# A change to a kernel

A Trainium2 kernel in raw Bass. Each change is traced through the code before it is run; then its result is given, and at the end why.

## The inputs

From the reference program:

~~~python
kernel_name = 'mk_decoder_preln_d2_seqx_r4_e1f229'
~~~

The reference program's inputs, by name, type and shape:

~~~text
x: float32 [8, 512, 256]
ctx_1024: float32 [8, 64, 256]
mask_Bx1xSxS2_bk1: bool [8, 1, 512, 64]
L0_attn_w_q: float32 [256, 1024]
L0_attn_w_k: float32 [256, 1024]
L0_attn_w_v: float32 [256, 1024]
L0_attn_w_proj: float32 [1024, 256]
L0_attn_b_proj: float32 [256]
L0_attn_ln_gamma: float32 [256]
L0_attn_ln_beta: float32 [256]
L0_xattn_Wq: float32 [256, 256]
L0_xattn_bq: float32 [256]
L0_xattn_Wk: float32 [256, 256]
L0_xattn_bk: float32 [256]
L0_xattn_Wv: float32 [256, 256]
L0_xattn_bv: float32 [256]
L0_ffn_W1: float32 [8, 1024, 256]
L0_ffn_b1: float32 [8, 1024]
L0_ffn_W2: float32 [8, 256, 1024]
L0_ffn_b2: float32 [8, 256]
L1_attn_gate_norm_w: float32 [256]
L1_attn_gate_in_norm_w: float32 [256]
L1_attn_gate_w: float32 [8, 256]
L1_attn_gp_norm_w: float32 [8, 256]
L1_attn_gp_w: float32 [8, 1024, 256]
L1_attn_dp_norm_w: float32 [8, 512]
L1_attn_dp_w: float32 [8, 256, 512]
L1_xattn_Wq: float32 [256, 256]
L1_xattn_bq: float32 [256]
L1_xattn_Wk: float32 [256, 256]
L1_xattn_bk: float32 [256]
L1_xattn_Wv: float32 [256, 256]
L1_xattn_bv: float32 [256]
L1_xattn_Wo: float32 [256, 256]
L1_xattn_bo: float32 [256]
L1_ffn_w1: float32 [1024, 256]
L1_ffn_b1: float32 [1024]
L1_ffn_w2: float32 [256, 1024]
L1_ffn_b2: float32 [256]
~~~

## The kernel

This version passes the check below. Parts that the changes do not touch are left out, as marked.

~~~python
from contextlib import ExitStack
import numpy as np
import concourse.bass as bass
from concourse import mybir
F32 = mybir.dt.float32
F16 = mybir.dt.float16
BF16 = mybir.dt.bfloat16
I32 = mybir.dt.int32
U32 = mybir.dt.uint32
U8 = mybir.dt.uint8
ALU = mybir.AluOpType
ACT = mybir.ActivationFunctionType
# ... lines 13 to 18 left out
TT = S // P
NT = B * TT
# ... lines 21 to 23 left out
RSQRT_SEED = float(0x5F3759DF)
class Core:
    def __init__(self, nc, ctx):
        self.nc, self.ctx = nc, ctx
        self.X = self.sb("X", [P, NT + TT, D], F32)
# ... lines 29 to 31 left out
        self.row_stats, self.mean_var = self.sb("row_stats", [P, NT, 6], F32), self.sb("mean_var", [P, NT, 2], F32)
# ... lines 33 to 37 left out
def row_statistics(core, n):
    core.nc.vector.bn_stats(core.row_stats[:, n, :], core.X[:, n, :])
def row_moments(core, dve):
    for n in range(NT):
        core.nc.vector.bn_aggr(core.mean_var[:, n, :], core.row_stats[:, n, :])
# ... lines 43 to 45 left out
class LayerNorm:
    def __init__(self, core, ctx, tag, eps):
        self.core, self.eps = core, eps
        self.stats = core.sb(f"{tag}_stats", [P, TT, 6], F32, ctx)
        self.mean_var = core.sb(f"{tag}_mean_var", [P, TT, 2], F32, ctx)
        self.var = core.sb(f"{tag}_var", [P, TT], F32, ctx)
        self.half = core.sb(f"{tag}_half", [P, TT], F32, ctx)
        self.rstd = core.sb(f"{tag}_rstd", [P, TT], F32, ctx)
        self.tmp = core.sb(f"{tag}_tmp", [P, TT], F32, ctx)
    def statistics(self, dve, rows):
        nc = self.core.nc
        for t in range(TT):
            nc.vector.bn_stats(self.stats[:, t, :], rows(t))
        dve.drain()
        for t in range(TT):
            nc.vector.bn_aggr(self.mean_var[:, t, :], self.stats[:, t, :])
        dve.drain()
    def inverse_root(self, dve, steps=range(3)):
        nc = self.core.nc
        if 0 in steps:
            nc.vector.tensor_scalar(self.var[:], self.mean_var[:, :, 1], self.eps, None, ALU.add)
            dve.drain()
        rsqrt(nc, dve, self.rstd[:], self.var[:], self.half[:], self.tmp[:], steps)
    def normalise(self, nc, t, out, row):
        return nc.vector.tensor_scalar(out, row, self.mean_var[:, t, 0:1], self.rstd[:, t:t + 1],
                                       ALU.subtract, ALU.mult)
def rsqrt(nc, dve, out, value, half, tmp, steps=range(3)):
    if 0 in steps:
        nc.vector.tensor_scalar(tmp.bitcast(I32), value.bitcast(I32), 1, None, ALU.arith_shift_right)
        nc.vector.tensor_scalar(half, value, -0.5, None, ALU.mult)
        dve.drain()
        nc.vector.tensor_scalar(out.bitcast(I32), tmp.bitcast(I32), -1.0, RSQRT_SEED, ALU.mult, ALU.add)
        dve.drain()
    for _ in steps:
        nc.vector.tensor_tensor(tmp, out, out, ALU.mult)
        dve.drain()
        nc.vector.tensor_tensor(tmp, tmp, half, ALU.mult)
# ... lines 83 to 88 stand in the diff
        loaded = core.sem("first_loaded")
        blank = core.sem("constants_blank")
        made = core.sem("constants_made")
        with nc.Block() as block:
            @block.sync
            def _(sp):
                sp.dma_start(core.X[:, 0:TT, :], x[0].rearrange("(t p) d -> p t d", p=P)).then_inc(loaded, 16)
                sp.wait_ge(loaded, 16)
            @block.vector
            def _(dve):
                nc.vector.memset(core.X[:, NT:NT + TT, :], 0.0)
                nc.vector.memset(core.ones_row[:], 1.0)
                dve.wait_ge(made, 1)
# ... lines 102 to 108 left out
def store_block(core, out):
    nc = core.nc
    with ExitStack() as ctx:
        stored = core.sem("stream_stored")
        with nc.Block() as block:
            @block.sync
            def _(sp):
                rows = out.rearrange("b s d -> (b s) d").rearrange("(t p) d -> p t d", p=P)
                for b in range(B):
                    sp.dma_start(rows[:, b * TT:(b + 1) * TT, :], core.X[:, b * TT:(b + 1) * TT, :]).then_inc(stored, 16)
                sp.wait_ge(stored, 16 * B)
def self_attention(core, x, w_q, w_k, w_v, w_proj, b_proj, gamma, beta):
    nc, X, ps, ident = core.nc, core.X, core.ps, core.ident
    H, HD = 16, 64
    HH = H * HD
    HC = HH // P
    KT = TT
# ... lines 126 to 130 left out
    with ExitStack() as ctx:
# ... lines 132 to 135 left out
        wp = sb("wp", [P, HC, D])
        bias, gam, bet = (sb(n, [P, D]) for n in ("bias", "gam", "bet"))
        peak, peak_all = sb("peak", [P, 3]), sb("peak_all", [P, 3])
        power, up, down = sb("power", [P, 3], I32), sb("up", [P, 3], I32), sb("down", [P, 3], I32)
        s_scale, probs_up = sb("s_scale", [P, 1]), sb("probs_up", [P, 1])
        ln = LayerNorm(core, ctx, "a_ln", 1e-5)
        ln_y = LayerNorm(core, ctx, "a_lny", 1e-6)
# ... lines 143 to 152 left out
        v_hi = sb("v_hi", [P, KT, H, HD + 1], F16)
        v_lo = sb("v_lo", [P, KT, H, HD], F16)
        probs = sb("probs", [P, 2, KT, S])
        p_hi, p_lo = sb("p_hi", [P, 2, KT, S], F16), sb("p_lo", [P, 2, KT, S], F16)
        inv = sb("inv", [P, 2, TT])
        o = sb("o", [P, 2, TT, P])
        oT = sb("oT", [P, HC, S])
# ... lines 160 to 165 left out
        xn_rows, xn_kept, xnT_made = sem("xn_rows"), sem("xn_kept"), sem("xnT_made")
# ... lines 167 to 181 left out
        PROJ_A = {10: 0, 12: 1, 14: 2, 0: 3}
        PROJ_B = {2: 0, 4: 1, 6: 2, 8: 3}
        TURN = {(2 * c + 3) % H: c for c in range(HC)}
        VALUES = {1: (1, 0), 3: (1, 1), 5: (1, 2), 7: (1, 3), 12: (0, 0), 13: (0, 1), 14: (0, 2), 15: (0, 3)}
        TURN_ROWS = 11
        NEXT = 12
        FIRST_V = ((0, 0), (0, 1), (0, 2), (0, 3))
        in_order = []
        for h in range(H):
            in_order.append(("qk", h))
            if h == TURN_ROWS:
                in_order += [("rows", c) for c in range(DC)]
            in_order.append(("proj", h) if h % 2 == 0 else ("turn", h))
            if h in VALUES:
                in_order.append(("v", VALUES[h]))
        bank_of = {job: n % 2 for n, job in enumerate(in_order)}
        st_bank = lambda n: ST + (1 if n == H * KT - 1 else n % 3)
        st_free = {H * KT - 1: 2, 1: 2}
        with nc.Block() as block:
            @block.sync
            def _(sp):
# ... lines 203 to 205 left out
                for dst, src in ((bias, b_proj), (gam, gamma), (bet, beta)):
# ... lines 207 to 233 left out
                with sp.Fori(0, B):
                    for c in range(HC):
# ... lines 236 to 239 left out
            def _(pe):
# ... lines 241 to 256 left out
                def product_v(half, t, bank):
                    take(bank)
                    for n, (i, j) in enumerate(PARTS):
                        for d in range(DC):
                            last = nc.tensor.matmul(ps[:, JOB + bank, :], xnT[:, i, d, t * P:(t + 1) * P],
                                                    wv[:, j, d, half * 512:(half + 1) * 512],
# ... lines 263 to 271 left out
                def project(half, t, bank):
                    if t == 0:
                        pe.wait_ge(oT_made, HC // 2)
                        pe.sem_inc(oT_made, -(HC // 2))
                    take(bank)
                    for c in range(half * HC // 2, (half + 1) * HC // 2):
                        last = nc.tensor.matmul(ps[:, JOB + bank, 0:D], oT[:, c, t * P:(t + 1) * P], wp[:, c, :],
                                                start=(c % (HC // 2) == 0), stop=(c % (HC // 2) == HC // 2 - 1))
                    last.then_inc(proj_full, 1)
                def rows(c, pair):
                    s = c % 2
                    if pair == 0:
                        pe.wait_ge(qd_loaded[s], 16 * 2)
                        pe.sem_inc(qd_loaded[s], -(16 * 2))
                    pe.wait_ge(row_taken, 1)
                    pe.sem_inc(row_taken, -1)
                    for j in (2 * pair, 2 * pair + 1):
                        last = nc.tensor.matmul(ps[:, ROW + j % 2, :], qd[:, s, j, :], qk[:, s, K_HI, :], start=True, stop=True)
                    last.then_inc(row_full, 1)
                def key_tile(h, k):
                    s, i, n = (h // 2) % 2, h % 2, h * KT + k
                    if k == 0:
                        if i == 0:
                            pe.wait_ge(ops_loaded[s], 16 * 6)
                            pe.sem_inc(ops_loaded[s], -(16 * 6))
                        pe.wait_ge(d_ready, 1)
                        pe.sem_inc(d_ready, -1)
                    pe.wait_ge(st_taken, st_free.get(n, 1))
                    pe.sem_inc(st_taken, -1)
                    keys = slice(k * P, (k + 1) * P)
                    nc.tensor.matmul(ps[:, st_bank(n), :], ops[:, s, i, A_K, keys], ops[:, s, i, A_Q, :], start=True, stop=False)
                    nc.tensor.matmul(ps[:, st_bank(n), :], ops[:, s, i, B_K, keys], ops[:, s, i, B_Q, :],
                                     start=False, stop=True).then_inc(st_full, 1)
                def values(h, tiles, frees=False):
                    if 0 in tiles:
# ... lines 307 to 315 left out
                    for t in tiles:
                        at = t * (HD + 1)
                        for k in range(KT):
                            hi, lo = (part[:, h % 2, k, t * P:(t + 1) * P] for part in (p_hi, p_lo))
                            first = nc.tensor.matmul(ps[:, AV, at:at + HD + 1], hi, v_hi[:, k, h, :], start=(k == 0), stop=False)
                            if frees and k == 0 and t == tiles[0]:
                                first.then_inc(ops_used, 1)
                            nc.tensor.matmul(ps[:, AV, at:at + HD], hi, v_lo[:, k, h, :], start=False, stop=False)
                            last = nc.tensor.matmul(ps[:, AV, at:at + HD + 1], lo, v_hi[:, k, h, :], start=False,
                                                    stop=(k == KT - 1))
                    if TT - 1 in tiles:
                        last.then_inc(av_full, 1)
                def batch(finish, more):
                    for h in range(H):
                        c = h // 2
                        ahead = more or h < NEXT
# ... lines 332 to 337 stand in the diff
                            pe.wait_ge(xn_rows, 1)
# ... lines 339 to 346 stand in the diff
                        key_tile(h, 2)
                        if h or finish:
                            values((h - 1) % H, (0, 1))
                        key_tile(h, 3)
                        if h or finish:
                            values((h - 1) % H, (2, 3), frees=(h % 2 == 1))
                        if h in PROJ_A and (h or finish):
                            project(0, PROJ_A[h], bank_of["proj", h])
                        if h in PROJ_B and finish:
                            project(1, PROJ_B[h], bank_of["proj", h])
                        if h in TURN and (h > 1 or finish):
                            turn_heads(TURN[h], bank_of["turn", h])
                        if h in VALUES and ahead:
                            product_v(*VALUES[h], bank_of["v", VALUES[h]])
                for bank in range(2):
# ... lines 362 to 369 left out
                pe.wait_ge(xnT_made, 1)
                pe.sem_inc(xnT_made, -1)
# ... lines 372 to 379 left out
                for pair, (half, t) in enumerate(FIRST_V):
                    rows(0, pair)
                    product_v(half, t, t % 2)
                batch(finish=False, more=True)
                with pe.Fori(0, B - 2):
                    batch(finish=True, more=True)
                batch(finish=True, more=False)
                values(H - 1, (0, 1))
                values(H - 1, (2, 3))
                project(0, PROJ_A[0], bank_of["proj", 0])
                turn_heads(HC - 1, bank_of["turn", 1])
                for h, t in PROJ_B.items():
# ... lines 392 to 401 left out
            def _(act):
# ... lines 403 to 411 left out
                def values_out(half, t, bank):
                    act.wait_ge(job_act, 1)
                    act.sem_inc(job_act, -1)
                    nc.scalar.activation(v_hi[:, t, half * 8:(half + 1) * 8, 0:HD],
# ... lines 416 to 419 left out
                    act.sem_inc(job_act, -1)
                    nc.scalar.activation(oT[:, c, :], ps[:, JOB + bank, :], ACT.Copy).then_inc(job_free[bank], 1)
                    act.drain().then_inc(oT_made, 1)
                def powers(h, k):
                    act.wait_ge(st_full, 1)
                    act.sem_inc(st_full, -1)
                    scores = ps[:, st_bank(h * KT + k), :]
                    nc.scalar.activation(p_hi[:, h % 2, k, :], scores, ACT.Exp, bias=probs_up[:], scale=s_scale[:])
                    nc.scalar.activation(probs[:, h % 2, k, :], scores, ACT.Exp, bias=probs_up[:],
                                         scale=s_scale[:]).then_inc(st_taken, 1)
                    if k % 2:
                        act.drain().then_inc((probs_ready_pool, probs_ready)[k // 2], 1)
# ... lines 432 to 442 stand in the diff
                            for d in range(DC):
                                rows_out(d, bank_of["rows", d])
                        for k in range(1, KT):
                            powers(h, k)
                        if h in TURN and (h > 1 or finish):
                            heads_out(TURN[h], bank_of["turn", h])
                for d in range(DC):
                    rows_out(d, d)
                act.wait_ge(up_made, 1)
                act.sem_inc(up_made, -1)
                for i, w in enumerate((wq, wk, wv)):
                    nc.scalar.activation(w[:, 0].rearrange("p c n -> p (c n)"), w_in[i], ACT.Copy,
                                         scale=up[:, i:i + 1].bitcast(F32)).then_inc(w_hi, 1)
                for c in range(2):
                    for i in range(2):
                        product_out(i, c, i)
                for half, t in FIRST_V:
                    values_out(half, t, t % 2)
                batch(finish=False, more=True)
                with act.Fori(0, B - 2):
                    batch(finish=True, more=True)
                batch(finish=True, more=False)
                heads_out(HC - 1, bank_of["turn", 1])
            @block.vector
            def _(dve):
                def normalise(b, tiles):
                    for t in tiles:
                        ln.normalise(nc, t, xn[:, t, :], X[:, b * TT + t, :])
                def rows_made():
                    dve.drain().then_inc(xn_rows, 1)
                    dve.drain().then_inc(xn_kept, 1)
                def rows_rest(c, bank):
                    dve.wait_ge(job_hi, 1)
                    dve.sem_inc(job_hi, -1)
                    nc.vector.scalar_tensor_tensor(out=xnT[:, 1, c, :], in0=ps[:, JOB + bank, :], scalar=ROWS_UP, in1=xnT[:, 0, c, :],
                                                   op0=ALU.mult, op1=ALU.subtract).then_inc(job_free[bank], 1)
                    if c == DC - 1:
                        dve.drain().then_inc(xnT_made, 1)
                def product_rest(q_or_k, c, bank):
                    dve.wait_ge(job_hi, 1)
                    dve.sem_inc(job_hi, -1)
                    nc.vector.scalar_tensor_tensor(out=qk[:, c % 2, (Q_LO, K_LO)[q_or_k], :], in0=ps[:, JOB + bank, :], scalar=PROD_DOWN,
                                                   in1=qk[:, c % 2, (Q_HI, K_HI)[q_or_k], :], op0=ALU.mult,
                                                   op1=ALU.subtract).then_inc(job_free[bank], 1)
                    dve.drain().then_inc((q_made, chunk_made)[q_or_k], 1)
                def values_rest(half, t, bank):
                    place = slice(half * 8, (half + 1) * 8)
                    dve.wait_ge(job_hi, 1)
                    dve.sem_inc(job_hi, -1)
                    nc.vector.scalar_tensor_tensor(out=v_lo[:, t, place, :], in0=ps[:, JOB + bank, :].rearrange("p (h d) -> p h d", d=HD),
                                                   scalar=PROD_DOWN, in1=v_hi[:, t, place, 0:HD], op0=ALU.mult,
                                                   op1=ALU.subtract).then_inc(job_free[bank], 1)
                    if t == TT - 1:
                        dve.drain().then_inc(v_made, 1)
                def row_max(c, pair):
                    dve.wait_ge(row_full, 1)
                    dve.sem_inc(row_full, -1)
                    nc.vector.tensor_reduce(top[:, c % 2, 2 * pair:2 * pair + 2], ps[:, ROW:ROW + 2, :], AX.X,
                                            ALU.max).then_inc(row_taken, 1)
                    if pair % 2:
                        dve.drain().then_inc(top_ready, 1)
                def rest(h):
                    dve.wait_ge(probs_ready, 1)
                    dve.sem_inc(probs_ready, -1)
                    nc.vector.tensor_tensor(p_lo[:, h % 2, 2:KT, :], probs[:, h % 2, 2:KT, :], p_hi[:, h % 2, 2:KT, :],
                                            ALU.subtract).then_inc(p_made, 1)
                def divide(h):
                    dve.wait_ge(av_full, 1)
                    dve.sem_inc(av_full, -1)
                    sums = ps[:, AV, 0:TT * (HD + 1)].rearrange("p (t d) -> p t d", d=HD + 1)
                    nc.vector.reciprocal(inv[:, h % 2], sums[:, :, HD])
                    dve.drain()
                    nc.vector.tensor_tensor(o[:, (h // 2) % 2, :, (h % 2) * HD:(h % 2 + 1) * HD], sums[:, :, 0:HD],
                                            inv[:, h % 2].unsqueeze(2).broadcast_to([P, TT, HD]), ALU.mult).then_inc(av_taken, 1)
                    if h % 2:
                        dve.drain().then_inc(o_made, 1)
                def add_projection(half, t, bank):
                    dve.wait_ge(proj_full, 1)
                    dve.sem_inc(proj_full, -1)
                    if half == 0 and t == 0:
                        dve.wait_ge(y_based, 1)
                        dve.sem_inc(y_based, -1)
                    nc.vector.tensor_tensor(y[:, t, :], ps[:, JOB + bank, 0:D], (y_base, y)[half][:, t, :],
# ... lines 526 to 539 stand in the diff
                                                       op0=ALU.mult, op1=ALU.add)
# ... lines 541 to 584 stand in the diff
                for i in range(2):
                    nc.vector.memset(ops[(1 - i) * HD:(2 - i) * HD, :, i, B_K, :], -1.0 / TOP_DOWN)
                nc.vector.tensor_scalar(ident_down[:], ident[:], TOP_DOWN, None, ALU.mult)
                dve.drain().then_inc(blank, 1)
                dve.sem_inc(y_base_used, 1)
                ln.statistics(dve, lambda t: X[:, t, :])
                ln.inverse_root(dve)
                normalise(0, range(TT))
                rows_made()
                for i in range(3):
                    dve.wait_ge(w_loaded[i], 16)
                    nc.vector.tensor_reduce(peak[:, i:i + 1], w_in[i], AX.X, ALU.max, apply_absolute_value=True)
                dve.drain().then_inc(peaked, 1)
# ... lines 598 to 603 left out
                nc.vector.tensor_scalar(power[:], peak_all[:].bitcast(I32), 23, None, ALU.arith_shift_right)
# ... lines 605 to 617 left out
                for i, w in enumerate((wq, wk, wv)):
                    dve.wait_ge(w_hi, 1)
                    dve.sem_inc(w_hi, -1)
                    nc.vector.scalar_tensor_tensor(out=flat(w, 1), in0=w_in[i], scalar=w_up[:, i:i + 1], in1=flat(w, 0),
                                                   op0=ALU.mult, op1=ALU.subtract).then_inc(w_split[i], 1)
# ... lines 623 to 627 left out
                for pair, (half, t) in enumerate(FIRST_V):
                    row_max(0, pair)
                    values_rest(half, t, t % 2)
                batch(0, finish=False, more=True)
                with dve.Fori(0, B - 2) as b:
                    batch(b + 1, finish=True, more=True)
                batch(B - 1, finish=True, more=False)
                rest(H - 1)
                divide(H - 1)
                add_projection(0, PROJ_A[0], bank_of["proj", 0])
                for h, t in PROJ_B.items():
                    add_projection(1, t, (h // 2) % 2)
                dve.drain()
                ln_y.statistics(dve, lambda t: y[:, t, :])
                ln_y.inverse_root(dve)
                add_normalised(B - 1, range(TT))
# ... lines 644 to 647 left out
            def _(pool):
# ... lines 649 to 672 left out
                def rest(h):
                    pool.wait_ge(probs_ready_pool, 1)
                    pool.sem_inc(probs_ready_pool, -1)
                    nc.gpsimd.tensor_tensor(p_lo[:, h % 2, 0:2, :], probs[:, h % 2, 0:2, :], p_hi[:, h % 2, 0:2, :],
                                            ALU.subtract).then_inc(p_made_pool, 1)
                def batch(b, finish, more):
                    for h in range(H):
                        c = h // 2
                        if more or c + 1 < HC:
                            diagonals((c + 1) % HC, h % 2)
                        rest(h)
                        if h == 2:
                            base()
                        if finish and h == 5:
# ... lines 687 to 693 left out
                batch(0, finish=False, more=True)
                with pool.Fori(0, B - 2) as b:
                    batch(b + 1, finish=True, more=True)
                batch(B - 1, finish=True, more=False)
                add_beta(B - 1)
                pool.drain()
class LookAhead:
    def __init__(self, core, ctx, tag, bank):
        self.core, self.bank = core, bank
        self.ln = LayerNorm(core, ctx, f"{tag}_ln", 1e-5)
        self.xn = core.sb(f"{tag}_xn", [P, TT, D], F32, ctx)
        self.xnT = core.sb(f"{tag}_xnT", [P, DC, S], F32, ctx)
        self.rows_made = core.sem(f"{tag}_rows_made", ctx)
        self.turned = core.sem(f"{tag}_turned", ctx)
        self.turned_out = core.sem(f"{tag}_turned_out", ctx)
    def rows(self, dve, b):
        ln, X = self.ln, self.core.X
        ln.statistics(dve, lambda t: X[:, b * TT + t, :])
        ln.inverse_root(dve)
        self.normalise(dve, b)
    def normalise(self, dve, b):
        for t in range(TT):
            self.ln.normalise(self.core.nc, t, self.xn[:, t, :], self.core.X[:, b * TT + t, :])
        dve.drain().then_inc(self.rows_made, 1)
    def turn(self, pe):
        pe.wait_ge(self.rows_made, 1)
        pe.sem_inc(self.rows_made, -1)
# ... lines 721 to 741 left out
def cross_attention(core, context, w_q, b_q, w_k, b_k, w_v, b_v):
    nc, X, ps, ident = core.nc, core.X, core.ps, core.ident
    KEYS = B * SK
    CT = KEYS // P
    with ExitStack() as ctx:
# ... lines 747 to 767 left out
        with nc.Block() as block:
# ... lines 769 to 784 left out
            def _(dve):
                ahead.rows(dve, 0)
# ... lines 787 to 806 left out
                def less_maximum():
# ... lines 808 to 812 left out
                    nc.vector.tensor_tensor(probs[:], scores, top[:].unsqueeze(2).broadcast_to([P, TT, SK]),
                                            ALU.subtract).then_inc(less_top, 1)
                def sequence(b, more):
# ... lines 816 to 818 left out
                    if more:
                        ahead.ln.statistics(dve, lambda t: X[:, (b + 2) * TT + t, :])
                        ahead.ln.inverse_root(dve)
                        less_maximum()
                        ahead.normalise(dve, b + 2)
# ... lines 824 to 833 left out
                ahead.rows(dve, 1)
# ... lines 835 to 916 left out
            def _(act):
# ... lines 918 to 937 left out
                def powers():
                    act.wait_ge(less_top, 1)
                    act.sem_inc(less_top, -1)
                    for t in range(TT):
                        nc.scalar.activation(probs[:, t, :], probs[:, t, :], ACT.Exp, scale=D ** -0.5, accum_out=sums[:, t:t + 1])
                    act.drain().then_inc(exp_done, 1)
                    act.drain().then_inc(exp_pe, 1)
                def sequence(more):
# ... lines 946 to 948 left out
                    if more:
                        powers()
                        ahead.turn_out(act)
                ahead.turn_out(act)
                powers()
# ... lines 954 to 956 left out
def linear_pair(core, w_1, b_1, w_2, b_2):
    nc, X, ps, ident = core.nc, core.X, core.ps, core.ident
    F = 1024
    FC = F // P
    with ExitStack() as ctx:
# ... lines 962 to 982 left out
        with nc.Block() as block:
# ... lines 984 to 999 left out
            def _(pe):
# ... lines 1001 to 1004 left out
                with pe.Fori(0, B // 2) as pair:
                    for j in range(2):
# ... lines 1007 to 1014 left out
                        pe.wait_ge(ahead.rows_made, 1)
                        pe.sem_inc(ahead.rows_made, -1)
# ... lines 1017 to 1049 left out
                pe.wait_ge(ahead.rows_made, 1)
                pe.sem_inc(ahead.rows_made, -1)
# ... lines 1052 to 1086 left out
            def _(dve):
                nc.vector.memset(ones[:], 1.0)
                ahead.rows(dve, 0)
# ... lines 1090 to 1093 left out
                with dve.Fori(0, B // 2) as pair:
                    for j in range(2):
# ... lines 1096 to 1110 left out
                        ahead.ln.statistics(dve, lambda t: X[:, (g + 1) * TT + t, :])
                        ahead.ln.inverse_root(dve)
                        dve.wait_ge(bias_added, 1)
                        dve.sem_inc(bias_added, -1)
                        for t in range(TT):
                            dve.wait_ge(out_full, 1)
                            dve.sem_inc(out_full, -1)
                            if t == 0:
                                ahead.normalise(dve, g + 1)
# ... lines 1120 to 1124 left out
def quantise_rows(nc, dve, rows, peak, step, per_step, scale_tile):
    nc.vector.tensor_reduce(peak, rows, AX.X, ALU.max, apply_absolute_value=True)
# ... lines 1127 to 1138 left out
class Routes:
# ... lines 1140 to 1157 left out
    def fetch(self, pool, tiles):
        for t in tiles:
# ... lines 1160 to 1177 left out
def experts(core, routes, gate_norm, gate_in_norm, gate_w, up_norm, up_w, down_norm, down_w):
    nc, X, ps, ident, ident16 = core.nc, core.X, core.ps, core.ident, core.ident16
    E, I, K = 8, 512, 2
# ... lines 1181 to 1184 left out
    RT = ROOM // P
# ... lines 1186 to 1190 left out
    with ExitStack() as outer:
# ... lines 1192 to 1194 left out
        with ExitStack() as ctx:
# ... lines 1196 to 1203 left out
            mean_var = core.mean_var
            value, half, tmp, rstd = (sb(n, [P, NT]) for n in ("value", "half", "tmp", "rstd"))
# ... lines 1206 to 1227 left out
            before = sb("before", [P, NT, E])
            counting, number, base = sb("counting", [P, E], I32), sb("number", [P, E]), sb("base", [P, E])
# ... lines 1230 to 1238 left out
            less_top, powers = sem("less_top"), sem("powers")
            kept_made, counts_full = sem("kept_made"), sem("counts_full")
            slots_made, sent = sem("slots_made"), lasting("sent")
            with nc.Block() as block:
# ... lines 1243 to 1263 left out
                def _(pool):
# ... lines 1265 to 1277 left out
                    with pool.Fori(0, B) as b:
                        seq = bass.ds(b * TT, TT)
                        for x, y, op in ((X, mean_var[:, seq, 0], ALU.subtract), (u, u_factor[:, seq], ALU.mult)):
# ... lines 1281 to 1292 left out
                def _(act):
# ... lines 1294 to 1309 left out
                    nc.scalar.activation(probs[:], logits[:], ACT.Exp).then_inc(powers, 1)
# ... lines 1311 to 1394 left out
                def _(dve):
# ... lines 1396 to 1407 left out
                    nc.vector.tensor_scalar(value[:], mean_var[:, :, 1], 1e-5, None, ALU.add)
                    dve.drain()
                    rsqrt(nc, dve, rstd[:], value[:], half[:], tmp[:])
                    nc.vector.tensor_tensor(mean_square[:], rstd[:], rstd[:], ALU.mult)
                    dve.drain()
                    nc.vector.tensor_tensor(mean_square[:], mean_square[:], mean_var[:, :, 1], ALU.mult)
# ... lines 1414 to 1416 left out
                    rsqrt(nc, dve, root[:], value[:], half[:], tmp[:])
                    nc.vector.tensor_tensor(u_factor[:], rstd[:], root[:], ALU.mult)
# ... lines 1419 to 1429 left out
                    nc.vector.scalar_tensor_tensor(out=gw[:], in0=gw[:], scalar=half_up[0:E, :], in1=gw_below[:],
                                                   op0=ALU.is_gt, op1=ALU.subtract).then_inc(gw_round, 1)
                    dve.sem_inc(v_used, 2)
                    with dve.Fori(0, B // 2) as pair:
                        for j in range(2):
                            dve.wait_ge(v_used, 1)
                            dve.sem_inc(v_used, -1)
                            for t in range(TT):
                                n = (pair * 2 + j) * TT + t
                                nc.vector.scalar_tensor_tensor(out=v[:, j * TT + t, :], in0=X[:, n, :],
                                                               scalar=mean_var[:, n, 0:1], in1=norm1[:],
                                                               op0=ALU.subtract, op1=ALU.mult)
# ... lines 1442 to 1454 left out
                    rsqrt(nc, dve, root[:], value[:], half[:], tmp[:])
                    nc.vector.tensor_tensor(factor[:], rstd[:], root[:], ALU.mult)
# ... lines 1457 to 1465 left out
                    rsqrt(nc, dve, root[:], value[:], half[:], tmp[:])
# ... lines 1467 to 1495 left out
                    nc.vector.tensor_tensor(logits[:], logits[:], every(top[:]), ALU.subtract).then_inc(less_top, 1)
                    dve.wait_ge(powers, 1)
                    dve.sem_inc(powers, -1)
# ... lines 1499 to 1526 left out
                    for e in range(E):
                        nc.vector.tensor_tensor_scan(before[:, :, e], ones_col[:], tile_count[:, :, e], 0.0, ALU.mult, ALU.add)
                    dve.drain()
                    nc.vector.tensor_tensor(before[:], before[:], tile_count, ALU.subtract)
                    dve.drain()
                    nc.vector.tensor_tensor(place[:], before[:], upto_count, ALU.add)
# ... lines 1533 to 1550 left out
                    with dve.Fori(0, E // 2) as pair:
                        for j in range(2):
# ... lines 1553 to 1568 left out
                            for i, w, part in parts:
                                nc.vector.scalar_tensor_tensor(out=w3[:, part], in0=flat(w), scalar=half_w[:, i:i + 1], in1=below[:, part],
                                                               op0=ALU.is_gt, op1=ALU.subtract)
# ... lines 1572 to 1575 left out
        with ExitStack() as ctx:
# ... lines 1577 to 1582 left out
            value, half, tmp, rstd, peak, per_step = (sb(n, [P, RT]) for n in ("value", "half", "tmp", "rstd", "peak", "per_step"))
# ... lines 1584 to 1598 left out
            with nc.Block() as block:
# ... lines 1600 to 1630 left out
                def _(act):
                    def whole(out, rows, ready, done):
                        act.wait_ge(ready, 1)
                        act.sem_inc(ready, -1)
                        nc.scalar.activation(out.rearrange("p t n -> p (t n)"), rows.rearrange("p t n -> p (t n)"), ACT.Identity,
# ... lines 1636 to 1763 left out
                def _(dve):
                    def mean_of(e, i):
                        return w_mean[:, bass.ds(e, 1), i]
                    def rows(e, j):
                        dve.wait_ge(x_loaded[j], 16)
                        dve.sem_inc(x_loaded[j], -16)
                        for t in range(RT):
                            nc.vector.tensor_tensor(a[:, t, :], x_in[:, j, t, :], up_n[:, e, :], ALU.mult)
                        dve.drain().then_inc(x_used, 1)
                        quantise_rows(nc, dve, a[:], peak[:], step[:, j], per_step[:],
                                      lambda t: (a[:, t, :], per_step[:, t:t + 1]))
                        nc.vector.tensor_scalar(step[:, j], step[:, j], mean_of(e, 0), None, ALU.mult)
                        dve.drain().then_inc(a_round, 1)
# ... lines 1777 to 1783 left out
                    def hidden_rows(e, j):
# ... lines 1785 to 1788 left out
                        rsqrt(nc, dve, rstd[:], value[:], half[:], tmp[:])
                        for t in range(RT):
                            nc.vector.scalar_tensor_tensor(out=h[:, j, t, :], in0=h[:, j, t, :], scalar=rstd[:, t:t + 1],
# ... lines 1792 to 1797 left out
                    def expert(e, j, last):
                        hidden(j, 0)
                        hidden(j, 1)
                        if not last:
                            rows(e + 1, (j + 1) % 2)
# ... lines 1803 to 1807 left out
                    rows(0, 0)
# ... lines 1809 to 1814 left out
def masked_attention(core, routes, context, mask, w_q, b_q, w_k, b_k, w_v, b_v, w_o, b_o):
    nc, X, ps, ident = core.nc, core.X, core.ps, core.ident
    H = 16
    HD = D // H
# ... lines 1819 to 1821 left out
    PC = H * SK // P
    with ExitStack() as ctx:
# ... lines 1824 to 1840 left out
        s = sb("s", [P, 2, H, SK])
        top, inv = sb("top", [P, 2, H]), sb("inv", [P, PC, 2])
# ... lines 1843 to 1849 left out
        sc_full, sc_taken, top_made, less_top, powers = (sem(n) for n in ("sc_full", "sc_taken", "top_made", "less_top", "powers"))
# ... lines 1851 to 1854 left out
        with nc.Block() as block:
# ... lines 1856 to 1875 left out
            def _(pool):
# ... lines 1877 to 1896 left out
                def less_maximum(t):
                    pool.wait_ge(top_made, 1)
                    pool.sem_inc(top_made, -1)
                    nc.gpsimd.tensor_tensor(s[:, t % 2], s[:, t % 2], top[:, t % 2].unsqueeze(2).broadcast_to([P, H, SK]),
                                            ALU.subtract).then_inc(less_top, 1)
# ... lines 1902 to 1919 left out
            def _(pe):
# ... lines 1921 to 1951 left out
                def turn_weights(t):
                    pe.wait_ge(powers, 1)
                    pe.sem_inc(powers, -1)
# ... lines 1955 to 1977 left out
                def sequence(b, more):
                    for t in range(TT):
# ... lines 1980 to 2001 left out
                        if t == 3 and more:
                            pe.wait_ge(ahead.rows_made, 1)
                            pe.sem_inc(ahead.rows_made, -1)
# ... lines 2005 to 2046 left out
            def _(act):
# ... lines 2048 to 2060 left out
                def power(t):
# ... lines 2062 to 2064 left out
                    nc.scalar.activation(flat, flat, ACT.Exp).then_inc(powers, 1)
# ... lines 2066 to 2103 left out
            def _(dve):
                nc.vector.memset(v_blocks[:], 1.0)
                routes.add(dve, 0)
                ahead.rows(dve, 0)
# ... lines 2108 to 2129 left out
                ahead.rows(dve, 1)
                dve.drain().then_inc(rows_kept, 1)
                def maximum(b, t):
                    dve.wait_ge(sc_full, 1)
                    dve.sem_inc(sc_full, -1)
                    nc.vector.scalar_tensor_tensor(
                        out=s[:, t % 2], in0=ps[:, SC:SC + 2, :].rearrange("p b (h k) -> p (b h) k", k=SK),
                        scalar=HD ** -0.5, in1=low[:, bass.ds(b * TT + t, 1), :].broadcast_to([P, H, SK]),
# ... lines 2138 to 2153 left out
                def sequence(b, more):
                    for t in range(TT):
# ... lines 2156 to 2169 left out
                        if more and t == 1:
                            ahead.ln.statistics(dve, lambda i: X[:, (b + 2) * TT + i, :])
                            ahead.ln.inverse_root(dve)
                        if more and t == 2:
                            ahead.normalise(dve, b + 2)
# ... lines 2175 to 2185 left out
def quantised_pair(core, w_1, b_1, w_2, b_2):
    nc, X, ps, ident, ident16 = core.nc, core.X, core.ps, core.ident, core.ident16
# ... lines 2188 to 2191 left out
    with ExitStack() as ctx:
# ... lines 2193 to 2195 left out
        mean_var = core.mean_var
        value, half, newton, rstd = (sb(n, [P, NT]) for n in ("value", "half", "newton", "rstd"))
# ... lines 2198 to 2220 left out
        rows_made, rows_used, x_scaled = sem("rows_made"), sem("rows_used"), sem("x_scaled")
# ... lines 2222 to 2229 left out
        with nc.Block() as block:
# ... lines 2231 to 2259 left out
            def _(pe):
                pe.sem_inc(turned_out, 2 * DC)
                with pe.Fori(0, B // 2) as pair:
                    for j in range(2):
                        pe.wait_ge(rows_made, 1)
                        pe.sem_inc(rows_made, -1)
# ... lines 2266 to 2379 left out
            def _(dve):
# ... lines 2381 to 2384 left out
                nc.vector.tensor_scalar(value[:], mean_var[:, :, 1], 1e-5, None, ALU.add)
                dve.drain()
                rsqrt(nc, dve, rstd[:], value[:], half[:], newton[:])
# ... lines 2388 to 2399 left out
                with dve.Fori(0, B // 2) as pair:
                    for j in range(2):
# ... lines 2402 to 2404 left out
                        for t in range(TT):
                            n = b * TT + t
                            nc.vector.tensor_scalar(xn[:, j, t, :], X[:, n, :], mean_var[:, n, 0:1], rstd[:, bass.ds(n, 1)],
                                                    ALU.subtract, ALU.mult)
                        dve.drain().then_inc(rows_made, 1)
# ... lines 2410 to 2528 left out
~~~

## The check

Each version is built for the chip and then run in the instruction-level simulator with its race detector on. The run must end, and the outputs must be finite and agree with the reference within bounds. A version can fail by a data race, a semaphore race, a deadlock, NaN or inf, wrong values, a read of memory that it has not written, or a refusal by the build. The simulator fills memory that was never written with NaN and refuses most reads of bytes that still belong to an earlier tile. The race detector takes semaphore waits and drains, with what follows from them, as order. Queue order serves between TensorE's matmuls and transposes, except in the row-tile case below; on another engine it does not order a compute instruction's write after an earlier compute instruction's read, whatever the distance. It also counts as data races, when nothing orders them, two engines on one PSUM bank and 32-partition quadrant, reads included; two matmuls from different row tiles of one tiling mode into one bank and quadrant; and two Pool instructions in which different Q7 cores both read or both write the same 16 partitions, the cores being counted from each operand's start partition. A wait on an engine's compute instruction covers its earlier compute instructions. Most reads of SBUF or PSUM bytes last written under another tensor's name are refused, padding included.

## Change 1, to the kernel above

~~~diff
--- before.py
+++ after.py
@@ -83,6 +83,14 @@
         dve.drain()
         nc.vector.scalar_tensor_tensor(out=out, in0=tmp, scalar=1.5, in1=out, op0=ALU.add, op1=ALU.mult)
         dve.drain()
+def rsqrt_seed(nc, dve, norm):
+    nc.vector.tensor_scalar(norm.var[:], norm.mean_var[:, :, 1], norm.eps, None, ALU.add)
+    dve.drain()
+    nc.vector.tensor_scalar(norm.tmp[:].bitcast(I32), norm.var[:].bitcast(I32), 1, None, ALU.arith_shift_right)
+    nc.vector.tensor_scalar(norm.half[:], norm.var[:], -0.5, None, ALU.mult)
+    dve.drain()
+    nc.vector.tensor_scalar(norm.rstd[:].bitcast(I32), norm.tmp[:].bitcast(I32), -1.0, RSQRT_SEED, ALU.mult, ALU.add)
+    dve.drain()
 def load_block(core, x):
     nc = core.nc
     with ExitStack() as ctx:
@@ -332,6 +340,9 @@
                         key_tile(h, 0)
                         if more or c + 1 < HC:
                             rows((c + 1) % HC, 2 * (h % 2))
+                        if h == NEXT and more:
+                            pe.wait_ge(xnT_made, 1)
+                            pe.sem_inc(xnT_made, -1)
                         if ahead:
                             product(h % 2, (c + 2) % HC, bank_of["qk", h])
                         if h == TURN_ROWS and more:
@@ -339,8 +350,6 @@
                             pe.sem_inc(xn_rows, -1)
                             for d in range(DC):
                                 turn_rows(d, bank_of["rows", d])
-                            pe.wait_ge(xnT_made, 1)
-                            pe.sem_inc(xnT_made, -1)
                         key_tile(h, 1)
                         if more or c + 1 < HC:
                             rows((c + 1) % HC, 2 * (h % 2) + 1)
@@ -432,11 +441,11 @@
                 def batch(finish, more):
                     for h in range(H):
                         c = h // 2
-                        powers(h, 0)
                         if h - 1 in VALUES and (more or h - 1 < NEXT):
                             values_out(*VALUES[h - 1], bank_of["v", VALUES[h - 1]])
                         if h == 0 and finish:
                             values_out(*VALUES[H - 1], bank_of["v", VALUES[H - 1]])
+                        powers(h, 0)
                         if more or h < NEXT:
                             product_out(h % 2, (c + 2) % HC, bank_of["qk", h])
                         if h == TURN_ROWS and more:
@@ -526,14 +535,24 @@
                                             ALU.add).then_inc(job_free[bank], 1)
                     if half == 0 and t == TT - 1:
                         dve.drain().then_inc(y_base_used, 1)
+                def seed(norm):
+                    rsqrt_seed(nc, dve, norm)
+                def moments(norm):
+                    dve.drain()
+                    for t in range(TT):
+                        nc.vector.bn_aggr(norm.mean_var[:, t, :], norm.stats[:, t, :])
+                    dve.drain()
+                    seed(norm)
                 def add_normalised(b, tiles):
+                    for t in tiles:
+                        nc.vector.scalar_tensor_tensor(out=z[:, t, :], in0=y[:, t, :], scalar=ln_y.mean_var[:, t, 0:1], in1=gam[:],
+                                                       op0=ALU.subtract, op1=ALU.mult)
+                    dve.drain()
+                    add_to_rows(b, tiles)
+                def add_to_rows(b, tiles):
                     if 0 in tiles:
                         dve.wait_ge(beta_added, 1)
                         dve.sem_inc(beta_added, -1)
-                    for t in tiles:
-                        nc.vector.scalar_tensor_tensor(out=z[:, t, :], in0=y[:, t, :], scalar=ln_y.mean_var[:, t, 0:1], in1=gam[:],
-                                                       op0=ALU.subtract, op1=ALU.mult)
-                    dve.drain()
                     for t in tiles:
                         row = X[:, b * TT + t, :]
                         nc.vector.scalar_tensor_tensor(out=row, in0=z[:, t, :], scalar=ln_y.rstd[:, t:t + 1], in1=row,
@@ -541,44 +560,57 @@
                 def batch(b, finish, more):
                     for h in range(H):
                         c = h // 2
+                        before = (h - 1) % H
+                        projected = before in (PROJ_A, PROJ_B)[before in PROJ_B] and (finish or h - 1 in PROJ_A and h > 1)
+                        new_values = before in VALUES and (finish if h == 0 else more or h - 1 < NEXT)
+                        def projection():
+                            half = 1 if before in PROJ_B else 0
+                            add_projection(half, (PROJ_A, PROJ_B)[half][before], bank_of["proj", before])
+                        if projected and new_values:
+                            projection()
+                        if h or finish:
+                            rest(before)
                         if more or c + 1 < HC:
                             row_max((c + 1) % HC, 2 * (h % 2))
-                        if h or finish:
-                            rest((h - 1) % H)
-                        if h - 1 in PROJ_A and (h > 1 or finish):
-                            add_projection(0, PROJ_A[h - 1], bank_of["proj", h - 1])
-                        if h - 1 in PROJ_B and finish:
-                            add_projection(1, PROJ_B[h - 1], bank_of["proj", h - 1])
-                        if h - 1 in VALUES and (more or h - 1 < NEXT):
-                            values_rest(*VALUES[h - 1], bank_of["v", VALUES[h - 1]])
-                        if h == 0 and finish:
-                            values_rest(*VALUES[H - 1], bank_of["v", VALUES[H - 1]])
+                        if projected and not new_values:
+                            projection()
+                        if new_values:
+                            values_rest(*VALUES[before], bank_of["v", VALUES[before]])
+                        if more or c + 1 < HC:
+                            row_max((c + 1) % HC, 2 * (h % 2) + 1)
                         if more or h < NEXT:
                             product_rest(h % 2, (c + 2) % HC, bank_of["qk", h])
                         if h == TURN_ROWS and more:
                             for d in range(DC):
                                 rows_rest(d, bank_of["rows", d])
-                        if more or c + 1 < HC:
-                            row_max((c + 1) % HC, 2 * (h % 2) + 1)
                         if h or finish:
-                            divide((h - 1) % H)
+                            divide(before)
+                        if more and h in (1, 2):
+                            for t in (2 * h - 2, 2 * h - 1):
+                                nc.vector.bn_stats(ln.stats[:, t, :], X[:, (b + 1) * TT + t, :])
                         if more and h == 3:
-                            ln.statistics(dve, lambda t: X[:, (b + 1) * TT + t, :])
-                        if more and h == 4:
-                            ln.inverse_root(dve)
-                        if more and h == 6:
-                            normalise(b + 1, range(2))
-                        if more and h == 7:
-                            normalise(b + 1, range(2, TT))
-                            rows_made()
-                        if finish and h == 9:
+                            moments(ln)
+                        if more and h in (4, 5):
+                            rsqrt(nc, dve, ln.rstd[:], ln.var[:], ln.half[:], ln.tmp[:], ((1,), (2, 3))[h - 4])
+                        if more and h in (6, 7, 8, 9):
+                            normalise(b + 1, (h - 6,))
+                            if h == 9:
+                                rows_made()
+                        if finish and before in PROJ_B:
+                            t = PROJ_B[before]
                             dve.drain()
-                            ln_y.statistics(dve, lambda t: y[:, t, :])
-                            ln_y.inverse_root(dve)
+                            nc.vector.bn_stats(ln_y.stats[:, t, :], y[:, t, :])
+                            dve.drain()
+                            nc.vector.bn_aggr(ln_y.mean_var[:, t, :], ln_y.stats[:, t, :])
+                            dve.drain()
+                            nc.vector.scalar_tensor_tensor(out=z[:, t, :], in0=y[:, t, :], scalar=ln_y.mean_var[:, t, 0:1], in1=gam[:],
+                                                           op0=ALU.subtract, op1=ALU.mult)
                         if finish and h == 10:
-                            add_normalised(b - 1, (0, 1))
-                        if finish and h == 11:
-                            add_normalised(b - 1, (2, 3))
+                            seed(ln_y)
+                        if finish and h in (11, 12):
+                            rsqrt(nc, dve, ln_y.rstd[:], ln_y.var[:], ln_y.half[:], ln_y.tmp[:], ((1,), (2, 3))[h - 11])
+                        if finish and h in (13, 14):
+                            add_to_rows(b - 1, ((0, 1), (2, 3))[h - 13])
                 nc.vector.memset(v_hi[:, :, :, HD:HD + 1], 1.0)
                 nc.vector.memset(probs_up[:], PROBS_UP)
                 nc.vector.memset(qd[:], 0.0)
~~~

### Trace

1. The hunks in order:
   - `rsqrt_seed`: new function. It writes `norm.var`, `tmp`, `half` and `rstd`, all [P, TT].
   - PE batch: the wait on `xnT_made` moves from after `turn_rows` at h = 11 to before `product` at h = `NEXT` = 12.
   - ACT batch: `values_out` of h-1 moves before `powers(h, 0)`. This touches `job_act`, the JOB banks, `v_hi` and `st_full`.
   - DVE helpers: `seed` and `moments` are new. `add_normalised` is split, so `z` is made before the wait on `beta_added`, and `add_to_rows` is new.
   - DVE batch: `projection`, `rest`, `row_max`, `values_rest` and `product_rest` are reordered. In particular the second `row_max` moves ahead of `product_rest` and `rows_rest`. The layer norms are spread over h = 1 to 9 (`ln`) and h = 3 to 14 (`ln_y`).

2. Does `rsqrt_seed` plus the step tuples give the old result? The old `range(3)` made the seed and ran three Newton rounds. The new calls pass `(1,)` and then `(2, 3)`. `if 0 in steps` is false for both, and `for _ in steps` runs once and then twice, so there are three rounds. Inside `rsqrt_seed`, `var` is drained before the shift and before the multiply by -0.5, and `tmp` is drained before `rstd`. The operands are the same SBUF views as before. `ln` is seeded at h = 3 through `moments`, and its rounds run at h = 4 and 5. `normalise` first reads `rstd` at h = 6, after the last `dve.drain()` of `rsqrt`. Equal.

3. `ln.stats`: h = 1 writes tiles 0, 1 and h = 2 writes tiles 2, 3. `moments` at h = 3 opens with `dve.drain()`, then aggregates. The source is `X[:, (b + 1) * TT + t, :]`, at most sequence B-1 because `more` is false for the last batch. In bounds.

4. `xn` is rewritten from h = 6. Could Pool's `base()` at its h = 2 still be reading it, if `xn` is what it reads? Its body is left out. Pool's `rest(3)` follows `base()` and increments `p_made_pool`. The PE line that would wait on it is in left-out lines of `values`. The first `xn` write is at h = 6 in both versions, so the change does not bring it earlier.

5. ACT: can `values_out(h-1)` ahead of `powers(h, 0)` block? PE issues `product_v` at the end of h-1, before `key_tile(h, 0)`. Its bank was last used two jobs earlier by `qk` of h-1, as in jobs qk1, turn1, v1. That bank is freed by `product_rest` on DVE, whose high half is ACT's `product_out` of h-1, already past. The new order also matches PE's issue order. It closes.

6. The projection guards. At h = 1, `before` = 0 and 0 is in `PROJ_A`, but `h > 1` is false, so it runs only with `finish`. At h = 11, 13, 15 `before` is 10, 12, 14, and `projected` is true in every batch. With `PROJ_B` keys 2, 4, 6, 8 it needs `finish`. `new_values` at h = 0 is `finish`, since `before` = 15 is in `VALUES`. All counts equal the old ones.

7. The `job_hi` order on DVE is `values_rest(h-1)`, `product_rest(h)`, `rows_rest`. ACT's order is `values_out(h-1)`, `product_out(h)`, `rows_out`. Consistent.

8. Now the moved `row_max`. Ordinary trip, h = 2: PE issues `key_tile(2, 0)`, `rows` pair 0, `product`, `key_tile(2, 1)`, `rows` pair 1. DVE issues `row_max` pair 0, any values, `row_max` pair 1, `product_rest(2)`. Does PE need `product_rest(2)` before `rows` pair 1? No job lies between `product` and that `rows`, so nothing between them takes a JOB bank. This trip goes through.

9. Trip h = 11 (`TURN_ROWS`) in the first batch, with `more=True`, c = 5, c + 1 = 6. PE order from the diff: `key_tile(11, 0)`; `rows(6, 2)`; `product(1, 7, bank_of["qk", 11])`; wait `xn_rows`; `turn_rows(d, bank_of["rows", d])` for every d; then `key_tile(11, 1)`; then `rows(6, 3)`. Only the last of these supplies the `row_full` for pair 3, through `last.then_inc(row_full, 1)`.

10. DVE order at h = 11: `before` = 10 is in `PROJ_A` and not in `VALUES`. So: `rest(10)`; `row_max(6, 2)`; `add_projection(0, 0, ...)`; `row_max(6, 3)`; and only then `product_rest(1, 7, ...)` and the `rows_rest` loop. `row_max(6, 2)` consumes the only `row_full` outstanding. `row_max(6, 3)` stands at `dve.wait_ge(row_full, 1)` until PE reaches `rows(6, 3)`.

11. Can PE get past `turn_rows`? `in_order` there reads proj 10, qk 11, rows 0, rows 1, rows 2, and so on, and `bank_of` is `n % 2`. Rows 0 uses proj 10's bank, freed by `add_projection`, which has run. Rows 1 uses qk 11's bank. That bank is freed by `.then_inc(job_free[bank], 1)` in `product_rest` for h = 11, which sits behind the blocked `row_max(6, 3)`. Rows 2 needs `rows_rest(0, ...)`, behind it too.

12. Might `turn_rows` not wait for its bank? Its body, `take`, and the initial credits are left out. But `rows_rest` returns a credit to `job_free[bank]` for each turned chunk, and the other printed jobs call `take(bank)`. Without a wait here, rows 1 would overwrite qk 11's bank before `product_rest` had read it. A spare credit would do the same to other jobs in a single physical bank. The passing order had `product_rest` and `rows_rest` before the second `row_max`, which agrees with `turn_rows` waiting.

13. Can another engine break the cycle? ACT's `product_out(11)` makes the high half, but the printed `job_free` increment for the product is DVE's. After `rows_out(0, ...)`, ACT waits for later chunks. Pool's `rest` needs later powers. Nothing supplies `row_full` or qk 11's `job_free`. The cycle is: PE at `turn_rows(1)` waits for DVE's `product_rest(11)`; DVE at `row_max(6, 3)` waits for PE's `rows(6, 3)`, queued behind `turn_rows`.

14. The moved `xnT_made` wait: `xnT` is next read by `product` at h = 12, and the wait stands before it. `rows_rest` increments it once after the last chunk. This is sound in itself, and does not help because `turn_rows` still precedes `rows(6, 3)`.

15. Remaining places, all from the second batch on. `z[:, t]` at h = 3, 5, 7, 9 reads `y` after `dve.drain()`, `stats` after a drain and `mean_var` after a drain. `add_to_rows` reads `z` at h = 13 and 14, with many drains between. `gam` is now read before `beta_added`; where its load is waited for is left out. That would be a possible race, but it lies after the first batch.

16. Weighing. Up to h = 10 of the first batch the new orders agree. At h = 11, PE and DVE wait for each other on every schedule, because both follow their own program order. The possible `gam` race comes later and is not reached. The forecast is a deadlock in the first batch of `self_attention`.

Verdict before the run: it deadlocks (chance of passing: 3 in 100).

### Result

The version deadlocked.

~~~text
DeadlockException: Deadlock detected!
simulate(): machine quiescent with 5 timeline(s) still parked — deadlock:
  Core 0: PE waits for ACT, ACT waits for PE.
  The program has branches, so an instruction said to be still to come may never run.
  Core 0: PE is stuck at I-1379 (EventSemaphore, just before kernel.py:255): a_job_free0 (Sem119) is 0 and must be >= 1. ACT I-5551 (Activation, kernel.py:430) would add 1, but comes 51 instructions after I-5484, where ACT is stuck; 46 more instructions would add to it.
  Core 0: ACT is stuck at I-5484 (EventSemaphore, just before kernel.py:415): a_job_act (Sem121) is 0 and must be >= 1. PE I-1383 (Matmult, kernel.py:255) would add 1, but comes 4 instructions after I-1379, where PE is stuck; 70 more instructions would add to it.
  Core 0: PL is stuck at I-8023 (EventSemaphore, just before kernel.py:698): a_top_ready (Sem133) is 0 and must be >= 1. DVE I-6793 (Drain, just before kernel.py:493) would add 1, but comes 2 instructions after I-6791, where DVE is stuck; 34 more instructions would add to it.
  Core 0: DVE is stuck at I-6791 (EventSemaphore, just before kernel.py:509): a_row_full (Sem131) is 0 and must be >= 1. PE I-1391 (Matmult, kernel.py:297) would add 1, but comes 10 instructions after I-1379, where PE is stuck; 68 more instructions would add to it.
  Core 0: SP is stuck at I-214 (EventSemaphore, just before kernel.py:236): a_chunk_made (Sem125) is 0 and must be >= 1. DVE I-6797 (Drain, just before kernel.py:486) would add 1, but comes 5 instructions after I-6791, where DVE is stuck; 16 more instructions would add to it.
~~~

## Trying a fix

Step 11 found this fault. PE is stuck on `a_job_free0`, the bank of qk 11 and rows 1. DVE's wait on `a_row_full` is `row_max(6, 3)`, ahead of `product_rest(1, 7, ...)`. PE's later `rows(6, 3)` would supply it; ACT, Pool and SP starve behind this pair.

~~~diff
--- before.py
+++ after.py
@@ -577,5 +577,5 @@
                         if new_values:
                             values_rest(*VALUES[before], bank_of["v", VALUES[before]])
-                        if more or c + 1 < HC:
+                        if (more or c + 1 < HC) and not (h == TURN_ROWS and more):
                             row_max((c + 1) % HC, 2 * (h % 2) + 1)
                         if more or h < NEXT:
@@ -584,4 +584,5 @@
                             for d in range(DC):
                                 rows_rest(d, bank_of["rows", d])
+                            row_max((c + 1) % HC, 2 * (h % 2) + 1)
                         if h or finish:
                             divide(before)
~~~

At h = 11 with `more`, DVE now frees qk 11's bank and every rows bank before it waits for pair 3, in PE's own order. Every other trip keeps the moved `row_max`, and each pair is still taken once. The remaining risk is one the deadlock hid: the earlier read of `gam`, whose load wait is left out and is likely covered by an earlier wait, or a race in the spread layer norms. Chance of passing: 82 in 100.

The patched version passed the check.

The run confirms that freeing qk 11's bank and the rows banks before `row_max` of pair 3 ends the cycle, though the patched version was not run on a chip. It cures the fault and adds no wait. It gives up the earlier `row_max` in one trip only, h = `TURN_ROWS` with `more`. The remark that the `gam` load is likely covered is a guess at left-out lines; no race showed. No other printed place needs mending.

## Why change 1 failed

Each engine takes its stream in order, and the increment that a wait needs must not stand behind that wait, directly or through another engine's wait; this follows from the printed waits and increments. Before the change, the DVE returned the bank credits of the product and of the turned rows before it asked for the second pair of rows, in the order in which the PE issues them. A chip would hang too, since the Trainium skill on debugging hangs lists an unsatisfiable set of semaphore waits as a cause.

The trace in hindsight. Steps 10 and 11 decided it, and the run bears out both waits.

Step 11's "Rows 2 needs `rows_rest(0, ...)`" and its "rows 2" in the job list do not fit the code: the preamble calls `rows_out(d, d)` with d as a bank, and the PE's `for bank in range(2)` and `n % 2` likely leave two banks, so that the last chunk is rows 1.

Step 13's "Pool's `rest` needs later powers" misses the block: Pool is parked on `a_top_ready`, which the drain after the stuck `row_max` would raise.

Step 12 inferred a wait in the left-out `turn_rows`; PE stuck on `a_job_free0` settles it. Step 15's doubt about `gam` was reached by the patched version, which keeps that read and reported no race.

To carry over. When one consumer is moved ahead of another on an engine, check at every trip, the special ones (here h = `TURN_ROWS`) included, that the producer engine can reach what the advanced consumer waits for without a buffer credit that the pushed-back consumer has still to return.
